# Reordering of the Vector engine's per-pair work in the first edge pass, with the message product split in two and the `red1` semaphore seeded

A Trainium2 kernel in raw Bass, reviewed for correctness before it was run.

## The reference

~~~python
import numpy as np
import jax
import jax.numpy as jnp
def _softmax(x, axis=-1):
    return jax.nn.softmax(x, axis=axis)
def _gelu(x):
    return jax.nn.gelu(x, approximate=True)
def _silu(x):
    return jax.nn.silu(x)
def _sigmoid(x):
    return jax.nn.sigmoid(x)
def _layernorm(x, axis=-1, eps=1e-05):
    m = jnp.mean(x, axis=axis, keepdims=True)
    v = jnp.var(x, axis=axis, keepdims=True)
    return (x - m) / jnp.sqrt(v + eps)
def _scatter_add(tgt, idx, src, axis=0):
    return tgt.at[idx].add(src)
def _segment_sum(src, seg, n):
    return jax.ops.segment_sum(src, seg, n)
kernel_name = 'mk_gnn_resnorm_d2_gnn_r16_25a2c8'
def setup_inputs(seed: int=0):
    np.random.seed(seed)
    _w = jnp.asarray
    def _rec_inputs():
        import jax
        import jax.numpy as jnp
        _gk = jax.random.key(seed)
        x = -0.0003713 + 1 * jax.random.normal(jax.random.fold_in(_gk, 1), (3125, 256), jnp.float32)
        _s = jax.random.randint(jax.random.fold_in(_gk, 2), (50000,), 0, 3125, jnp.int32)
        _d = jax.random.randint(jax.random.fold_in(_gk, 3), (50000,), 0, 3125, jnp.int32)
        _loop = jnp.arange(3125, dtype=jnp.int32)
        src = jnp.concatenate([_s, _d, _loop])
        dst = jnp.concatenate([_d, _s, _loop])
        _o = jnp.argsort(dst, stable=True)
        src = src[_o]
        dst = dst[_o]
        return (x, src, dst)
    x, src, dst = _rec_inputs()
    def _L0_gnn_setup():
        import jax, jax.numpy as jnp
        import numpy as np
        import math
        N_NODES = 3125
        N_EDGES = 100000
        C = 256
        H = 8
        HD = C // H
        def _layernorm(x, g, b, eps=1e-05):
            mu = jnp.mean(x, axis=-1, keepdims=True)
            var = jnp.mean(jnp.square(x - mu), axis=-1, keepdims=True)
            return (x - mu) * jax.lax.rsqrt(var + eps) * g + b
        key = jax.random.key(seed)
        ks = jax.random.split(key, 16)
        s = 0.02
        d = {'feat': jax.random.normal(ks[0], (N_NODES, C), jnp.float32), 'edge_src': jax.random.randint(ks[1], (N_EDGES,), 0, N_NODES), 'edge_dst': jax.random.randint(ks[2], (N_EDGES,), 0, N_NODES), 'Wq': jax.random.normal(ks[3], (C, C), jnp.float32) * s, 'bq': jnp.zeros((C,), jnp.float32), 'Wk': jax.random.normal(ks[4], (C, C), jnp.float32) * s, 'bk': jnp.zeros((C,), jnp.float32), 'Wv': jax.random.normal(ks[5], (C, C), jnp.float32) * s, 'bv': jnp.zeros((C,), jnp.float32), 'Wp': jax.random.normal(ks[6], (C, C), jnp.float32) * s, 'bp': jnp.zeros((C,), jnp.float32), 'ln_g': jnp.ones((C,), jnp.float32), 'ln_b': jnp.zeros((C,), jnp.float32), 'W1': jax.random.normal(ks[7], (4 * C, C), jnp.float32) * s, 'b1': jnp.zeros((4 * C,), jnp.float32), 'W2': jax.random.normal(ks[8], (C, 4 * C), jnp.float32) * s, 'b2': jnp.zeros((C,), jnp.float32)}
        return d
    _L0_gnn_all = _L0_gnn_setup()
    _L0_gnn_in = {k: v for k, v in _L0_gnn_all.items() if k in ('Wq', 'bq', 'Wk', 'bk', 'Wv', 'bv', 'Wp', 'bp', 'ln_g', 'ln_b', 'W1', 'b1', 'W2', 'b2')}
    del _L0_gnn_all
    def _L1_gnn_setup():
        import jax, jax.numpy as jnp
        import numpy as np
        N_NODES = 625
        N_EDGES = 20000
        D_IN = 256
        D_OUT = 256
        NEG_SLOPE = 0.2
        key = jax.random.key(seed)
        ks = jax.random.split(key, 8)
        feature = jax.random.normal(ks[0], (N_NODES, D_IN), dtype=jnp.float32)
        src = jax.random.randint(ks[1], (N_EDGES,), 0, N_NODES, dtype=jnp.int32)
        dst = jax.random.randint(ks[2], (N_EDGES,), 0, N_NODES, dtype=jnp.int32)
        s = 1.0 / np.sqrt(D_IN)
        W_s = jax.random.normal(ks[3], (D_OUT, D_IN), dtype=jnp.float32) * s
        W_t = jax.random.normal(ks[4], (D_OUT, D_IN), dtype=jnp.float32) * s
        W_attn = jax.random.normal(ks[5], (1, D_OUT), dtype=jnp.float32) * (1.0 / np.sqrt(D_OUT))
        W_fc = jax.random.normal(ks[6], (D_OUT, D_IN), dtype=jnp.float32) * s
        b_fc = jnp.zeros((D_OUT,), dtype=jnp.float32)
        return {'feature': feature, 'src': src, 'dst': dst, 'W_s': W_s, 'W_t': W_t, 'W_attn': W_attn, 'W_fc': W_fc, 'b_fc': b_fc}
    _L1_gnn_all = _L1_gnn_setup()
    _L1_gnn_in = {k: v for k, v in _L1_gnn_all.items() if k in ('W_s', 'W_t', 'W_attn', 'W_fc', 'b_fc')}
    del _L1_gnn_all
    return {'x': x, 'src': src, 'dst': dst, 'L0_gnn_Wq': _L0_gnn_in['Wq'], 'L0_gnn_bq': _L0_gnn_in['bq'], 'L0_gnn_Wk': _L0_gnn_in['Wk'], 'L0_gnn_bk': _L0_gnn_in['bk'], 'L0_gnn_Wv': _L0_gnn_in['Wv'], 'L0_gnn_bv': _L0_gnn_in['bv'], 'L0_gnn_Wp': _L0_gnn_in['Wp'], 'L0_gnn_bp': _L0_gnn_in['bp'], 'L0_gnn_ln_g': _L0_gnn_in['ln_g'], 'L0_gnn_ln_b': _L0_gnn_in['ln_b'], 'L0_gnn_W1': _L0_gnn_in['W1'], 'L0_gnn_b1': _L0_gnn_in['b1'], 'L0_gnn_W2': _L0_gnn_in['W2'], 'L0_gnn_b2': _L0_gnn_in['b2'], 'L1_gnn_W_s': _L1_gnn_in['W_s'], 'L1_gnn_W_t': _L1_gnn_in['W_t'], 'L1_gnn_W_attn': _L1_gnn_in['W_attn'], 'L1_gnn_W_fc': _L1_gnn_in['W_fc'], 'L1_gnn_b_fc': _L1_gnn_in['b_fc']}
def reference(x, src, dst, L0_gnn_Wq, L0_gnn_bq, L0_gnn_Wk, L0_gnn_bk, L0_gnn_Wv, L0_gnn_bv, L0_gnn_Wp, L0_gnn_bp, L0_gnn_ln_g, L0_gnn_ln_b, L0_gnn_W1, L0_gnn_b1, L0_gnn_W2, L0_gnn_b2, L1_gnn_W_s, L1_gnn_W_t, L1_gnn_W_attn, L1_gnn_W_fc, L1_gnn_b_fc):
    import jax
    import jax.numpy as jnp
    def _L0_gnn_ref(feat, edge_src, edge_dst, Wq, bq, Wk, bk, Wv, bv, Wp, bp, ln_g, ln_b, W1, b1, W2, b2):
        import jax, jax.numpy as jnp
        import numpy as np
        import math
        N_NODES = 3125
        N_EDGES = 100000
        C = 256
        H = 8
        HD = C // H
        def _layernorm(x, g, b, eps=1e-05):
            mu = jnp.mean(x, axis=-1, keepdims=True)
            var = jnp.mean(jnp.square(x - mu), axis=-1, keepdims=True)
            return (x - mu) * jax.lax.rsqrt(var + eps) * g + b
        n = feat.shape[0]
        q = (feat @ Wq.T + bq).reshape(n, H, HD)
        k = (feat @ Wk.T + bk).reshape(n, H, HD)
        v = (feat @ Wv.T + bv).reshape(n, H, HD)
        score = jnp.einsum('ehd,ehd->eh', q[edge_dst], k[edge_src])
        score = jnp.clip(score / math.sqrt(HD), -10.0, 10.0)
        smax = jax.ops.segment_max(score, edge_dst, num_segments=n)
        smax = jnp.where(jnp.isfinite(smax), smax, 0.0)
        ex = jnp.exp(score - smax[edge_dst])
        den = jax.ops.segment_sum(ex, edge_dst, num_segments=n)
        alpha = ex / den[edge_dst]
        wv = jax.ops.segment_sum(alpha[:, :, None] * v[edge_src], edge_dst, num_segments=n).reshape(n, C)
        y = wv @ Wp.T + bp
        x = feat + y
        h = _layernorm(x, ln_g, ln_b)
        h = jax.nn.gelu(h @ W1.T + b1, approximate=False) @ W2.T + b2
        return x + h
    def _L1_gnn_ref(feature, src, dst, W_s, W_t, W_attn, W_fc, b_fc):
        import jax, jax.numpy as jnp
        import numpy as np
        N_NODES = 625
        N_EDGES = 20000
        D_IN = 256
        D_OUT = 256
        NEG_SLOPE = 0.2
        n = feature.shape[0]
        proj_s = feature @ W_s.T
        proj_t = feature @ W_t.T
        z = proj_s[src] + proj_t[dst]
        z = jnp.where(z >= 0, z, NEG_SLOPE * z)
        e = (z @ W_attn.T)[:, 0]
        m = jax.ops.segment_max(e, src, num_segments=n)
        m = jnp.where(jnp.isfinite(m), m, 0.0)
        e_exp = jnp.exp(e - m[src])
        denom = jax.ops.segment_sum(e_exp, src, num_segments=n)
        alpha = e_exp / denom[src]
        msg = feature[src] * alpha[:, None]
        agg = jax.ops.segment_sum(msg, dst, num_segments=n)
        return agg @ W_fc.T + b_fc
    x = _layernorm(x + _L0_gnn_ref(x, src, dst, L0_gnn_Wq, L0_gnn_bq, L0_gnn_Wk, L0_gnn_bk, L0_gnn_Wv, L0_gnn_bv, L0_gnn_Wp, L0_gnn_bp, L0_gnn_ln_g, L0_gnn_ln_b, L0_gnn_W1, L0_gnn_b1, L0_gnn_W2, L0_gnn_b2), axis=-1)
    x = _layernorm(x + _L1_gnn_ref(x, src, dst, L1_gnn_W_s, L1_gnn_W_t, L1_gnn_W_attn, L1_gnn_W_fc, L1_gnn_b_fc), axis=-1)
    return x
_drawn_inputs = setup_inputs
def setup_inputs(seed=0):
    import zlib
    import numpy as np
    out = dict(_drawn_inputs(seed))
    spreads = {'L0_gnn_bq': (0.0, 0.8),
     'L0_gnn_bk': (0.0, 0.8),
     'L0_gnn_bv': (0.0, 0.319),
     'L0_gnn_bp': (0.0, 0.1),
     'L0_gnn_ln_g': (1.0, 0.6),
     'L0_gnn_ln_b': (0.0, 0.8),
     'L0_gnn_b1': (0.0, 0.348),
     'L0_gnn_b2': (0.0, 0.1),
     'L1_gnn_b_fc': (0.0, 0.1)}
    factors = {'L0_gnn_Wq': 8.0, 'L0_gnn_Wk': 8.0, 'L0_gnn_Wv': 5.967}
    for name, (base, spread) in spreads.items():
        noise = np.random.default_rng([zlib.crc32(name.encode()), seed]).standard_normal(out[name].shape)
        drawn = base * np.exp(spread * noise) if base else spread * noise
        out[name] = jnp.asarray(drawn.astype(out[name].dtype))
    for name, factor in factors.items():
        out[name] = (out[name] * factor).astype(out[name].dtype)
    return out
~~~

## The kernel before

This version passed the check below.

Parts that the change does not touch are left out, as marked.

~~~python
from contextlib import ExitStack
import numpy as np
import concourse.bass as bass
from concourse import mybir
ALU = mybir.AluOpType
ACT = mybir.ActivationFunctionType
AX = mybir.AxisListType.X
F32 = mybir.dt.float32
BF16 = mybir.dt.bfloat16
I32 = mybir.dt.int32
I16 = mybir.dt.int16
P = 128
N_NODES = 3125
C = 256
H = 8
HD = C // H
FF = 4 * C
KC = C // P
NF = FF // P
E_DRAWN = 50000
N_EDGES = 2 * E_DRAWN + N_NODES
W = -(-N_NODES // P)
NP = W * P
FAKE = NP - 1
T = -(-N_EDGES // P)
TB = -(-T // P)
TPAD = TB * P
WN = N_NODES // W
G = 30
S = 10
THIRDS = G // S
PAIRS = G // 2
SLOTS = S // 2
FLIGHT = 5
AHEAD = 9
LEAD = 5
RING = 3
R = 2 * RING
HALVES = G // R
LOWS = 4
BLOCKS = -(-T // G)
PARTS = 3
PIECE = G // PARTS
SPAN = 2 * R
LOOKED = THIRDS * SPAN
STREAM = (R, R, R)
VISITS = 678
LOW = 512
CW = C + 2
ROW = CW + C
NB = 5
ROOM = W * 3 * CW // 2
BATCHES = W // NB
SETTLED = -(-(BATCHES - 1) * NB * P // WN)
EARLIEST = -(-NB * P // WN)
EPS = 1e-5
SLOPE = 0.2
CLIP = 10.0 * float(HD) ** 0.5
SCORE_SCALE = 1.0 / float(HD) ** 0.5
FAR = 3.0e38
FAR_NODE = 100000.0
SPREAD = 60.0
assert W % NB == 0 and TPAD >= T + 2 * G and G == THIRDS * S and WN * W == N_NODES and VISITS > W * BLOCKS + 2
def build(nc, io):
    ctx = ExitStack()
    with ctx:
        def sb(name, shape, dt=F32):
            return ctx.enter_context(nc.sbuf_tensor("sb_" + name, shape, dt))
        def psum(name, shape, dt=F32):
            return ctx.enter_context(nc.psum_tensor("ps_" + name, shape, dt))
        def sem(name):
            return ctx.enter_context(nc.semaphore(name))
        def dram(name, shape, dt=F32):
            return nc.dram_tensor(name, shape, dt, kind="Internal").ap()
# ... lines 75 to 205 left out
        hid = stage[:, 0:4, :].rearrange("p (b f) n -> p b (f n)", b=2).rearrange("p b (f n) -> p b f n", n=P)
        def batch_rows(region, at):
            return region[:, at:at + NB * C].rearrange("p (s c) -> p s c", s=NB)
        B = NB * C
# ... lines 210 to 320 left out
        QKV = [
# ... lines 322 to 324 left out
        SMALL = [
# ... lines 326 to 329 left out
        CONSTS = [
# ... lines 331 to 339 left out
        CONST_ALL = 16 * len(CONSTS)
        FIELDS = {"tile": (0, T - 1), "node": (1, N_NODES - WN), "parity": (2, 1)}
# ... lines 342 to 366 left out
        def landed(eng, L, total, v, p):
            eng.wait_ge(gathered[p], (v + total) * 32 + 32 if L else v * 32 + 32)
        def pair(p):
            return slice(2 * (p % FLIGHT), 2 * (p % FLIGHT) + 2)
        def half(h):
            return slice(h * R, (h + 1) * R)
        def later(v, p):
            return (v, p) if p < PAIRS else (v + 1, p - PAIRS)
        def chunk(p):
# ... lines 376 to 382 left out
        STREAMED = [[p for p in range(PAIRS) if streamed(p) and chunk(p) == c] for c in range(THIRDS)]
        GATHERED = [[p for p in range(PAIRS) if not streamed(p) and chunk(p) == c] for c in range(THIRDS)]
        EARLY = (PAIRS + 1) // 2
# ... lines 386 to 393 left out
        NV_ORDER = tiles("st0", 0) + tiles("mv0", 0) + [("rs0", 0)] + tiles("h", 0)
        NA_ORDER = tiles("hT", 0)
        NT_ORDER = tiles("hT", 0)
        NP_ORDER = [(name, it) for it in range(BATCHES) for name in ("xy", "xm", "xr", "xrb")]
# ... lines 398 to 406 left out
        NVS, NAS, NTS, NPS = counted(NV_ORDER), counted(NA_ORDER), counted(NT_ORDER), counted(NP_ORDER)
        NDS = steps(["acc", "shift", "den0", "den1", "den2", "agg"])
        DGS = steps(["shift", "dst", "gathered", "streamed"])
        ND = len(NDS)
        GVS = steps(["agg", "y0", "y1", "st", "mv", "rs", "out"])
        GV = len(GVS)
        GAS = steps(["aggT", "sqrt"])
        GA = len(GAS)
        GTS = steps(["aggT", "y"])
        GT = len(GTS)
        FVS = steps(["iota", "dsum", "den0", "den1", "den2", "recip0", "rest0", "recip1", "rest1", "recip2", "lane", "hi", *(f"feat{i}" for i in range(NB))])
# ... lines 418 to 421 left out
        ZS = steps(["dots", "low", "masked", "kept", "added"])
        DS = steps(["ex", "part0", "left1", "part1", "left2", "part2"])
# ... lines 424 to 455 left out
        GRAPH = [(src_i[:], io["src"]), (dst_i[:], io["dst"]), (dst_rows, io["dst_r"].rearrange("(b p) e -> p b e", p=P)),
                 (src_rows, io["src_r"].rearrange("(b p) e -> p b e", p=P)),
                 (block_rows, io["dst_r"][0:BLOCKS * G, :].rearrange("(k t) e -> k (t e)", t=PIECE))]
        GRAPH_ALL = 16 * len(GRAPH)
        TABLES = {"blocks": 24, "linked": 53, "past": 55, "read": 56}
        @block.sync
        def _(sp):
# ... lines 463 to 479 left out
            def edge_pass(L):
# ... lines 481 to 540 left out
                def run():
                    sp.wait_ge(part_out, all_parts)
                    if L == 0:
                        visit(0)
                        visit(1)
                        with sp.Fori(0, total - 2) as u:
                            visit(sp.snap(u + 2), u)
                        sp.wait_ge(slots_free[0], total * PAIRS + 6)
                        sp.sem_inc(sp_seen, 1)
                        sp.wait_ge(y_stored, most_stored(sp) * 16 + 1)
# ... lines 551 to 554 left out
                        products_out(visit_before(sp))
                        sp.wait_ge(slots_free[0], total * PAIRS + PAIRS)
                        sp.sem_inc(sp_seen, 1)
                        load_inputs(3)
# ... lines 559 to 582 left out
            sp.dma_start(y_rows[N_NODES:NP, :].unsqueeze(0),
                         zeros[:, 0:C].unsqueeze(1).broadcast_to([1, NP - N_NODES, C])).then_inc(y_clear, 16)
            first_parts, first_pass = edge_pass(0)
            first_parts()
# ... lines 587 to 618 left out
            for c in range(THIRDS):
                sp.wait_ge(x_out[c], total * 16 + 1)
                sp.sem_inc(sp_seen, 1)
            sp.wait_ge(slots_free[1], total * PAIRS + PAIRS)
            sp.sem_inc(sp_seen, 1)
            for i in range(NB):
# ... lines 625 to 631 left out
            def indices(tile, c):
                at, n = 2 * GATHERED[c][0], 2 * len(GATHERED[c])
                sp.dma_start(idx[:, at:at + n], io["src"][:, bass.ds(tile + at, n)]).then_inc(idx_in[2][c], 16)
            def features(v):
                node = visit_value(sp, "node", v)
# ... lines 637 to 662 left out
            def visit(v, earlier=None):
                fetch(v + 1)
                after, = value()
                for c in range(THIRDS):
# ... lines 667 to 669 left out
                    if GATHERED[c]:
                        indices(after, c)
                    sp.wait_ge(slots_free[2], v * PAIRS + PAIRS + STREAMED[c][-1] + 1)
                    sp.sem_inc(sp_seen, 1)
                    stream(after, c)
# ... lines 675 to 699 left out
        def _(pool):
# ... lines 701 to 711 left out
            def slot_free(L, v, p):
                pool.wait_ge(slots_free[L], v * PAIRS + p + 1)
                pool.sem_inc(pool_seen, 1)
            def expansions_seen(L, v, p):
# ... lines 716 to 747 left out
            for it in range(BATCHES):
# ... lines 749 to 753 left out
                pool.sem_inc(pool_seen, 1)
                pool.tensor_tensor(batch, batch, bp[:].unsqueeze(1).broadcast_to([P, NB, C]), ALU.add).then_inc(npl, 1)
                pool.wait_ge(npl, NPS["xm", it] + 1)
                pool.sem_inc(pool_seen, 1)
                pool.tensor_tensor(rows, rows, batch, ALU.add).then_inc(npl, 1)
                pool.wait_ge(npl, NPS["xr", it] + 1)
                pool.sem_inc(pool_seen, 1)
                pool.tensor_tensor(rows, rows, b2[:].unsqueeze(1).broadcast_to([P, NB, C]), ALU.add).then_inc(npl, 1)
            pool.wait_ge(proj_stored, 32 * W + 1)
            pool.wait_ge(x1_in, W // NB * 16 + 1)
# ... lines 764 to 777 left out
        def _(pe):
# ... lines 779 to 808 left out
            def expand(L, width, parity, v, p):
                if p == 0:
                    pe.wait_ge(node_in[L], v * 16 + 16)
                if p % RING == 0:
                    pe.wait_ge(hot_t[L], v * HALVES + p // RING + 2)
                if L == 0:
                    pe.wait_ge(mul1, v * PAIRS + p + 1)
                else:
                    pe.wait_ge(slots_free[1], v * PAIRS + p + 1 + PAIRS - RING)
                for i in (0, 1):
                    into = px[:, p % FLIGHT, i * C:i * C + width] if L == 0 else px[:, 2 * (p % RING) + i, 0:width]
                    mm = pe.matmul(into, hots_t[:, 2 * p + i, :], flat(visit_rows[:, bass.ds(parity, 1), 0:width]), start=True, stop=True)
                mm.then_inc(expd[L], 1)
            def sum_pair(v, p, earlier):
                pe.wait_ge(hot[0], v * PAIRS + p + 4)
                pe.wait_ge(slots_free[0], v * PAIRS + p + 1 + PAIRS)
                if p == 0:
                    pe.wait_ge(opened, v + 1)
# ... lines 827 to 847 left out
            fetch, value = visit_registers(pe, "pe0", "parity")
            def visits(v, earlier=None, last=False):
                parity, = value()
                for p in range(PAIRS):
# ... lines 852 to 964 left out
            def sum_rows(v, p):
# ... lines 966 to 971 left out
                for i in (0, 1):
                    mm = pe.matmul(into, weights[:, 2 * p + i, :], x_slots(p)[:, i, :], start=(i == 0 and p % EARLY == 0), stop=True,
                                   skip_group_check=True)
                mm.then_inc(slots_free[2], 1)
            def look(v):
                pe.wait_ge(low_hot, v + 1)
# ... lines 978 to 1017 left out
        def _(act):
# ... lines 1019 to 1042 left out
            def node_distances(L, v, h):
                act.wait_ge(drow_in[L][h], v * 16 + 16)
                act.wait_ge(expd[L], v * PAIRS + (h + 1) * RING)
                act.sem_inc(act_seen, 1)
                act.activation(hots_t[:, half(h), :], drow[:, h], ACT.Abs, bias=nn_tab[:, bass.ds(v, 1)]).then_inc(far[L], 1)
# ... lines 1048 to 1050 left out
            def edge_distances(t0, v, p):
                act.wait_ge(hot[0], v * PAIRS + p + 1)
                act.sem_inc(act_seen, 1)
                for i, j in enumerate(flight(p)):
                    ins = act.activation(away[:, j, :], iota_w[:], ACT.Abs, bias=ndst_f[:, bass.ds(t0 + (2 * p + i), 1)])
                ins.then_inc(far_e, 1)
            def edge_onehots(v, p):
                act.wait_ge(far_e, v * PAIRS + p + 1)
                act.wait_ge(summed, v * PAIRS + p + 1 + FLIGHT - RING)
                act.activation(onehot[:, places(p), :], away[:, places(p), :], ACT.Relu, bias=1.0, scale=-1.0).then_inc(hot[0], 1)
            def exps(v, p):
                act.wait_ge(clp1, v * PAIRS + p + 1)
                act.wait_ge(summed, v * PAIRS + p + 1)
                act.activation(sums_in[:, pair(p), C:C + H], score[:, p % FLIGHT], ACT.Exp, scale=SCORE_SCALE).then_inc(exp1, 1)
            def window_nodes(v, earlier=None):
                if earlier is not None:
# ... lines 1067 to 1077 left out
            fetch, value = visit_registers(act, "act", "tile")
            def visits(v, earlier=None, last=False):
                t0, = value()
                for p in range(PAIRS):
# ... lines 1082 to 1128 left out
            def h_copied(it, s):
                after_pe("hT", it, s)
                for c in range(KC):
                    ins = act.activation(hT[:, s, c, :], tbank[s % 2][:, c * P:(c + 1) * P], ACT.Identity, bias=lnb[:, c:c + 1], scale=lng[:, c:c + 1])
                ins.then_inc(na, 1)
            for s in range(NB):
                h_copied(0, s)
            for it in range(BATCHES):
                more = it + 1 < BATCHES
                for s in range(NB):
# ... lines 1139 to 1141 left out
                    for f in range(NF):
                        ins = act.activation(hid[:, s % 2, f, :], px[:, 2 * (s % 2) + f // 4, (f % 4) * P:(f % 4 + 1) * P], ACT.Gelu, bias=b1[:, f:f + 1])
                    ins.then_inc(na, 1)
                if more:
                    first_roots(it + 1)
# ... lines 1147 to 1186 left out
        def _(dve):
# ... lines 1188 to 1196 left out
            def qkv_rows(first, end):
                for i in range(first, end):
                    it, s, b = i // NB, i % NB, 2 + 2 * (i % 2)
                    dve.wait_ge(xt_used, i + 1)
                    dve.sem_inc(dve_seen, 1)
                    dve.wait_ge(kv_stored[s], it * 16 + 1)
                    dve.tensor_tensor(stage[:, s, :], px[:, b, :], bqkv[:, 0:2 * C], ALU.add).then_inc(kv_row_ready, 1)
# ... lines 1204 to 1212 left out
            dve.wait_ge(tables, 4)
            lo_b = tile_lo[:].unsqueeze(1).broadcast_to([P, W, TB])
            hi_b = tile_hi[:].unsqueeze(1).broadcast_to([P, W, TB])
            dve.tensor_tensor(hit2[:, 0], lo_b, tcon[:, 1], ALU.is_le).then_inc(tables, 1)
            dve.tensor_tensor(hit2[:, 1], hi_b, tcon[:, 0], ALU.is_ge).then_inc(tables, 1)
            dve.wait_ge(tables, 6)
            dve.tensor_tensor(hit[:], hit2[:, 0], hit2[:, 1], ALU.mult).then_inc(tables, 1)
            dve.wait_ge(tables, 7)
            dve.tensor_tensor(hit2[:], hit[:].unsqueeze(1).broadcast_to([P, 2, W, TB]), tcon[:, 2:4], ALU.mult).then_inc(tables, 1)
            dve.wait_ge(tables, 8)
            dve.tensor_reduce(span[:], hit2[:], AX, ALU.max).then_inc(tables, 1)
# ... lines 1224 to 1240 left out
            n = 20
            def link(ins):
                nonlocal n
                n += 1
                ins.then_inc(tables, 1)
                dve.wait_ge(tables, n)
            qkv_rows(2, 3)
# ... lines 1248 to 1278 left out
            link(dve.tensor_tensor_scan(wf[:, 2], wf[:, 1], wf[:, 3], 0.0, ALU.add, ALU.add))
            link(dve.tensor_scalar(wf[:, 4, 0:1], by_block[0:1, 0:1], float(BLOCKS), None, ALU.mult))
            link(dve.scalar_tensor_tensor(out=wf[:, 4, 1:2], in0=wf[:, 2, W - 1:W], scalar=by_block[0:1, 1:2], in1=wf[:, 4, 0:1], op0=ALU.mult, op1=ALU.add))
            link(dve.tensor_copy(vtot[:, 0:1], wf[:, 4, 1:2]))
            link(dve.tensor_tensor(vtot[:, 1:5], wf[:, 4, 1:2].broadcast_to([1, 4]), before_end[:], ALU.subtract))
            link(dve.tensor_scalar(wf[:, 3], wf[:, 1], -float(G), None, ALU.mult))
            link(dve.tensor_tensor(wf[:, 3], wf[:, 3], wf[:, 0], ALU.subtract))
            link(dve.tensor_tensor(wf[:, 3, 0:W - 1], wf[:, 3, 0:W - 1], wf[:, 0, 1:W], ALU.add))
            assert n == TABLES["linked"], n
            dve.wait_ge(tab_pe, 2)
            link(dve.tensor_copy(cols[0:W - 1, :], pn[0:W - 1, 0:2]))
            link(dve.tensor_scalar(past[0:W - 1], visit[0:W - 1], cols[0:W - 1, 0:1], None, ALU.is_ge))
            assert n == TABLES["past"], n
            qkv_rows(5, 6)
            dve.wait_ge(tab_pe, 3)
            dve.tensor_scalar(n_tab[:, 0:LOW], pa[:, 0:LOW], by_block[:, 1:2], float(WN), ALU.mult, ALU.mult)
            dve.scalar_tensor_tensor(out=past[0:1, 0:LOW], in0=visit[0:1, 0:LOW], scalar=float(G), in1=px[0:1, 0, 0:LOW], op0=ALU.mult, op1=ALU.add)
            dve.scalar_tensor_tensor(out=past[0:1, LOW:VISITS], in0=visit[0:1, LOW:VISITS], scalar=float(G), in1=px[0:1, 1, 0:VISITS - LOW],
                                     op0=ALU.mult, op1=ALU.add)
            link(dve.tensor_scalar(n_tab[:, LOW:VISITS], pn[:, 2 * LOW - VISITS:LOW], by_block[:, 1:2], float(WN), ALU.mult, ALU.mult))
            link(dve.scalar_tensor_tensor(out=n_tab[:, 0:BLOCKS], in0=block_n[:, 0], scalar=by_block[:, 0:1], in1=n_tab[:, 0:BLOCKS], op0=ALU.mult, op1=ALU.add))
            qkv_rows(6, 7)
            link(dve.tensor_scalar(past[0:1, :], past[0:1, :], wf[:, 0, 0:1], float(T - 1), ALU.add, ALU.min))
            link(dve.tensor_scalar(past[0:1, :], past[0:1, :], by_block[0:1, 1:2], None, ALU.mult))
            link(dve.tensor_scalar(excess[0:1, 0:BLOCKS], visit[0:1, 0:BLOCKS], by_block[0:1, 0:1], float(G), ALU.mult, ALU.mult))
            link(dve.tensor_tensor(past[0:1, 0:BLOCKS], past[0:1, 0:BLOCKS], excess[0:1, 0:BLOCKS], ALU.add))
            dve.tensor_copy(vtab[:, VISITS:2 * VISITS], n_tab[0:1, :])
            dve.tensor_scalar(nn_tab[:], n_tab[:], -1.0, lanes[:, 1:2], ALU.mult, ALU.add)
            link(dve.tensor_copy(vtab[:, 0:VISITS], past[0:1, :]))
            dve.sem_inc(vtab_done, 1)
            qkv_rows(7, 8)
            dve.tensor_copy(short_early, dst_rows).then_inc(short_set, 1)
            dve.tensor_scalar(src_rows, src_rows, P - 1, None, ALU.bitwise_and).then_inc(lo_set, 1)
            dve.wait_ge(lo_set, 1)
            dve.tensor_copy(lo_early, src_rows).then_inc(lo_set, 1)
            qkv_rows(8, W)
            dve.wait_ge(qkv_out, 2 * W + 1)
            dve.sem_inc(dve_seen, 1)
            dve.wait_ge(part_out, BATCHES * 16 + 1)
            dve.scalar_tensor_tensor(out=moved[:, 1:VISITS], in0=n_tab[:, 0:VISITS - 1], scalar=lanes[:, 0:1], in1=n_tab[:, 1:VISITS],
                                     op0=ALU.add, op1=ALU.subtract).then_inc(moved_set, 1)
            dve.wait_ge(moved_set, 1)
            dve.sem_inc(q_ready, 1)
            total = visit_count(dve)
            dve.sem_inc(summed, FLIGHT)
            dve.sem_inc(opened, 1)
            dve.sem_inc(mul1, FLIGHT)
            dve.sem_inc(slots_free[0], PAIRS)
            dve.sem_inc(slots_free[1], PAIRS)
            dve.sem_inc(expd[0], PAIRS)
            dve.sem_inc(wp_act, 1)
            dve.sem_inc(expd[1], PAIRS)
            dve.sem_inc(dpe, HALVES)
            dve.sem_inc(proj_stored, 1)
            dve.sem_inc(y_stored, 1)
            def products(v, p):
                dve.wait_ge(expd[0], v * PAIRS + p + 1 + PAIRS)
                landed(dve, 0, total, v, p)
                dve.tensor_tensor(prod[:, p % 3].rearrange("p (j c) -> p j c", j=2), px[:, p % FLIGHT, :].rearrange("p (j c) -> p j c", j=2),
                                  kv_pairs[p][:, :, 0:C], ALU.mult).then_inc(mul1, 1)
            def scores(v, p):
                dve.wait_ge(mul1, v * PAIRS + p + 1 + FLIGHT)
                dve.tensor_reduce(score[:, p % FLIGHT], prod[:, p % 3].rearrange("p (j h d) -> p j h d", j=2, h=H), AX, ALU.add).then_inc(red1, 1)
            def clipped(v, p):
                dve.wait_ge(red1, v * PAIRS + p + 1)
                dve.scalar_tensor_tensor(out=score[:, p % FLIGHT], in0=score[:, p % FLIGHT], scalar=CLIP,
                                         in1=floor[:].rearrange("p (j h) -> p j h", j=2), op0=ALU.min, op1=ALU.max).then_inc(clp1, 1)
            def messages(v, p):
                dve.wait_ge(exp1, v * PAIRS + p + 1)
                dve.tensor_tensor(sums_in[:, pair(p), 0:C].rearrange("p j (h d) -> p j h d", h=H),
                                  kv_pairs[p][:, :, C:2 * C].rearrange("p j (h d) -> p j h d", h=H),
                                  sums_in[:, pair(p), C:C + H].unsqueeze(3).broadcast_to([P, 2, H, HD]),
                                  ALU.mult).then_inc(slots_free[0], 1)
            def sums_kept(v):
                dve.wait_ge(summed, v * PAIRS + EARLY + FLIGHT)
                dve.tensor_copy(agg[:], pa[:, 0:C + H]).then_inc(opened, 1)
            def finish(v, step):
                if step == "acc":
                    dve.wait_ge(opened, v + 2)
                    dve.wait_ge(summed, v * PAIRS + PAIRS + FLIGHT)
                    dve.tensor_tensor(agg[:], agg[:], px[:, FLIGHT, 0:C + H], ALU.add).then_inc(nd, 1)
                    dve.tensor_scalar(shift_hot[:], iota[:], moved[:, bass.ds(v + 1, 1)], None, ALU.is_equal).then_inc(nd, 1)
                if step == "den0":
                    dve.wait_ge(nd, v * ND + NDS["acc"])
                    dve.tensor_scalar(den[:, 0], agg[:, C:C + H], 0.0, None, ALU.is_equal).then_inc(nd, 1)
                if step == "den1":
                    dve.wait_ge(nd, v * ND + NDS["den0"])
                    dve.tensor_tensor(den[:, 1], den[:, 0], agg[:, C:C + H], ALU.add).then_inc(nd, 1)
                if step == "den2":
                    dve.wait_ge(nd, v * ND + NDS["den1"])
                    dve.reciprocal(den[:, 2], den[:, 1]).then_inc(nd, 1)
                if step == "agg":
                    dve.wait_ge(nd, v * ND + NDS["den2"])
                    dve.tensor_tensor(normed.rearrange("p (h d) -> p h d", h=H), agg[:, 0:C].rearrange("p (h d) -> p h d", h=H),
                                      den[:, 2].unsqueeze(2).broadcast_to([P, H, HD]), ALU.mult).then_inc(nd, 1)
            FINISH = ["acc", "den0", "den1", "den2", "agg"]
            def visits(v, earlier=None, last=False):
                for p in range(PAIRS):
                    if earlier is not None and 1 <= p <= len(FINISH):
                        finish(earlier, FINISH[p - 1])
                    if p + 3 < PAIRS or not last:
                        clipped(*later(v, p + 3))
                    if p + 6 < PAIRS or not last:
                        products(*later(v, p + 6))
                    if p + 4 < PAIRS or not last:
                        scores(*later(v, p + 4))
                    messages(v, p)
                    if p == EARLY + 2:
                        sums_kept(v)
            for p in range(6):
                if p >= 3:
                    clipped(0, p - 3)
                products(0, p)
                if p >= 2:
                    scores(0, p - 2)
            visits(0)
            with dve.Fori(0, total - 2) as u:
                visits(dve.snap(u + 1), u)
            visits(last_visit(dve), visit_before(dve), last=True)
            dve.sem_inc(nv, 1)
            dve.sem_inc(ndot, 1)
            dve.sem_inc(x1_in, 1)
            def first_statistics(it):
                dve.wait_ge(npl, NPS["xm", it] + 1)
                for s in range(NB):
                    dve.bn_stats(stats0[:, s], y_rooms[it][:, s]).then_inc(nv, 1)
                for s in range(NB):
                    dve.wait_ge(nv, NVS["st0", it, s] + 1)
                    dve.sem_inc(dve_seen, 1)
                    dve.bn_aggr(mv0[:, s], stats0[:, s]).then_inc(nv, 1)
            def first_norm(it):
                dve.wait_ge(na0, it + 1)
                dve.reciprocal(rstd0[:, 1, :], rstd0[:, 0, :]).then_inc(nv, 1)
                dve.wait_ge(nv, NVS["rs0", it] + 1)
                for s in range(NB):
                    dve.tensor_scalar(h0[:, s], y_rooms[it][:, s], mv0[:, s, 0:1], rstd0[:, 1, s:s + 1], ALU.subtract, ALU.mult).then_inc(nv, 1)
            finish(last_visit(dve), "acc")
            first_statistics(0)
            for step in FINISH[1:]:
                finish(last_visit(dve), step)
            first_norm(0)
            def sums_out_of(it, s):
                dve.wait_ge(nt, NTS["mlp", it, s])
                dve.tensor_tensor(xs[:, s], px[:, 4 + s % 2, 0:C], x_rooms[it][:, s], ALU.add).then_inc(nv, 1)
            for it in range(BATCHES):
                more = it + 1 < BATCHES
                if more:
                    first_statistics(it + 1)
                dve.wait_ge(npl, NPS["xrb", it] + 1)
                for s in range(3):
                    sums_out_of(it, s)
                if more:
# ... lines 1431 to 1436 left out
                for s in range(NB):
                    dve.wait_ge(nv, NVS["st1", it, s] + 1)
                    dve.sem_inc(dve_seen, 1)
                    dve.bn_aggr(mv[:, s], stats[:, s]).then_inc(nv, 1)
                dve.wait_ge(na, NAS["sqrt1", it])
                dve.reciprocal(rstd[:, 1, :], rstd[:, 0, :]).then_inc(nv, 1)
                dve.wait_ge(nv, NVS["rs1", it] + 1)
                if it == 0:
                    dve.wait_ge(y_stored, total * 16 + 1)
                    dve.sem_inc(dve_seen, 1)
                dve.wait_ge(x1_in, it * 16 + 1)
                for s in range(NB):
# ... lines 1449 to 1463 left out
            dve.wait_ge(part_out, 2 * (W // NB) * 16 + 1)
            dve.tensor_copy(low_iota, iota_b[:].unsqueeze(2).broadcast_to([P, P, G]))
            dve.tensor_copy(iota_j, iota_b[:, 0:W].unsqueeze(2).broadcast_to([P, W, G])).then_inc(fv, 1)
            dve.wait_ge(fv, FVS["iota"])
            def weighed(v, step):
                def done(name):
                    dve.wait_ge(dsplit, v * len(DS) + DS[name])
                if step == "high":
                    t0 = visit_value(dve, "tile", v)
                    dve.tensor_tensor(hi_hot, iota_j, src_hib[:, bass.ds(t0, G)].unsqueeze(1).broadcast_to([P, W, G]), ALU.is_equal).then_inc(dh, 1)
                if step == "ex":
                    dve.wait_ge(den_ex, v + 1)
# ... lines 1476 to 1484 left out
                if step.startswith("low"):
# ... lines 1486 to 1488 left out
                    dve.tensor_tensor(lo_hot[:, some], low_iota[:, some],
                                      src_lob[:, bass.ds(t0, G)].unsqueeze(1).broadcast_to([P, P // LOWS, G]), ALU.is_equal)
                if step in ("spread0", "spread1", "spread2"):
                    a = int(step[-1])
                    done(f"part{a}")
                    dve.wait_ge(dh, v + 1)
                    ins = dve.tensor_tensor(hi_ex[:, a], hi_hot, ex_parts[:, a].unsqueeze(1).broadcast_to([P, W, G]), ALU.mult)
                    if a == 2:
                        ins.then_inc(dv, 1)
            WEIGHED = {0: ["low0"], 1: ["low1"], 2: ["high"], 3: ["ex", "low2"], 4: ["part0"], 5: ["spread0", "left1"], 6: ["part1", "low3"],
                       7: ["left2", "spread1"], 8: ["part2"], 9: ["spread2"]}
            def scored(v, earlier=None, second=False):
                t0 = visit_value(dve, "tile", v)
                attn_high = attn_hi[:] if earlier is None or second else attn_bank
                def rows(p):
                    dve.wait_ge(expd[1], v * PAIRS + p + 1 + PAIRS)
                    landed(dve, 1, total, v, p)
                    dve.tensor_tensor(zbuf[:, pair(p), 0:C], px[:, places(p), 0:C], proj_slots(p)[:, :, 0:C], ALU.add)
                    dve.tensor_tensor(low_dots[:, :, 2 * p:2 * p + 2].rearrange("p c j -> p j c"), px[:, places(p), C:CW],
                                      proj_slots(p)[:, :, C:CW], ALU.add).then_inc(slots_free[1], 1)
                def attend(p):
                    dve.wait_ge(slots_free[1], v * PAIRS + p + 1 + PAIRS)
                    for i in (0, 1):
                        ins = dve.scalar_tensor_tensor(out=prod[:, p % 3, i * C:i * C + C], in0=zbuf[:, 2 * (p % FLIGHT) + i, 0:C], scalar=0.0, in1=attn_high,
                                                       op0=ALU.max, op1=ALU.mult, accum_out=dots[:, 0, 2 * p + i:2 * p + i + 1])
                    if p == PAIRS - 1:
                        ins.then_inc(zs, 1)
                rows(0)
                for p in range(PAIRS):
# ... lines 1518 to 1523 left out
                    if second and p == 2:
                        dve.wait_ge(shift_pe, 2)
                        dve.tensor_scalar(shift[:], pa[:, P:P + 1], -1.0, None, ALU.mult).then_inc(shift_set, 1)
                    if earlier is not None:
                        for step in WEIGHED.get(p, []):
                            weighed(earlier, step)
                def at(name):
                    return v * len(ZS) + ZS[name]
                dve.wait_ge(zs, at("dots"))
                dve.tensor_tensor(dots[:, 1], dots[:, 0], low_dots[:, 0], ALU.add).then_inc(zs, 1)
                dve.wait_ge(zs, at("low"))
                dve.tensor_tensor(dots[:, 2], dots[:, 1], low_dots[:, 1], ALU.mult).then_inc(zs, 1)
                dve.tensor_copy(kept, low_dots[:, 1]).then_inc(zs, 1)
                dve.wait_ge(zs, at("kept"))
                if earlier is None:
                    dve.tensor_reduce(top[:, 0:1], dots[:, 2], AX, ALU.max).then_inc(shift_set, 1)
                some = e_all[:, bass.ds(t0, G)]
                dve.tensor_tensor(some, some, dots[:, 2], ALU.add).then_inc(zs, 1)
                dve.wait_ge(zs, at("added"))
                dve.sem_inc(dve_seen, 1)
            scored(0)
            scored(1, 0, second=True)
            dve.tensor_copy(attn_bank, attn_hi[:]).then_inc(shift_set, 1)
            dve.wait_ge(shift_set, 4)
            dve.sem_inc(dve_seen, 1)
            with dve.Fori(0, total - 2) as u:
                scored(dve.snap(u + 2), dve.snap(u + 1))
            for c in range(THIRDS):
                dve.wait_ge(x_out[c], total * 16 + 1)
                dve.sem_inc(dve_seen, 1)
            last = last_visit(dve)
            for step in ("low0", "low1", "low2", "low3", "high", "ex", "part0", "spread0", "left1", "part1", "spread1", "left2", "part2", "spread2"):
                weighed(last, step)
            dve.memset(e_all[:, T:TPAD], -FAR).then_inc(sv, 1)
            dve.tensor_reduce(rng[:, 0:1], e_all[:, 0:T], AX, ALU.max).then_inc(ev, 1)
# ... lines 1559 to 1561 left out
            dve.wait_ge(dpe, total * HALVES + HALVES)
            dve.sem_inc(dve_seen, 1)
            dve.tensor_reduce(dsum[:], pn[:, 0:3 * W].rearrange("p (a w) -> p w a", a=3), AX, ALU.add).then_inc(fv, 1)
            dve.wait_ge(ep, 1)
# ... lines 1566 to 1575 left out
            with dve.If_ne(slow, 0):
# ... lines 1577 to 1617 left out
                by_lane = node_max_all.rearrange("p (w n) -> p w n", n=P)
                dve.tensor_tensor(by_lane, by_lane, ident[:].unsqueeze(1).broadcast_to([P, W, P]), ALU.mult).then_inc(sv, 1)
                dve.wait_ge(sv, NP * 11 + 9)
                dve.tensor_reduce(dsum[:], by_lane, AX, ALU.add).then_inc(sv, 1)
# ... lines 1622 to 1637 left out
            dve.tensor_copy(lane, lanes[:, 0:1]).then_inc(fv, 1)
            dve.tensor_copy(hi_iota, iota_b[:, 0:W].unsqueeze(1).broadcast_to([P, 3, W])).then_inc(fv, 1)
            dve.wait_ge(fv, FVS["hi"])
            dve.wait_ge(ea, 1)
# ... lines 1642 to 1644 left out
            def high_onehots(v):
                t0 = dve.value_load(vtab[0:1, bass.ds(v, 1)], min_val=0, max_val=T - 1)
                high = src_hib[:, bass.ds(t0, LOOKED)].rearrange("p (c j) -> p c j", c=THIRDS)[:, :, 0:R]
                for c in range(THIRDS):
                    ins = dve.tensor_tensor(hi_g[:, c].rearrange("p (j n) -> p j n", j=R),
                                            hi_iota.rearrange("p a w -> p (a w)").unsqueeze(1).broadcast_to([P, R, 3 * W]),
                                            high[:, c].unsqueeze(2).broadcast_to([P, R, 3 * W]), ALU.is_equal)
                ins.then_inc(hi_set, 1)
            def reciprocals(v):
                dve.wait_ge(hi_set, v + 1)
# ... lines 1655 to 1664 left out
            def output(v):
                def at(name):
                    return v * GV + GVS[name]
                dve.wait_ge(gt, v * GT + GTS["y"])
                dve.tensor_tensor(sums_out, pn[:, C:2 * C], bfc[:], ALU.add).then_inc(gv, 1)
                dve.wait_ge(gv, at("y0"))
                dve.sem_inc(dve_seen, 1)
                dve.wait_ge(x1_row_in, v * 16 + 16)
                dve.tensor_tensor(sums_out, sums_out, x1_rows, ALU.add).then_inc(gv, 1)
                dve.wait_ge(gv, at("y1"))
                dve.bn_stats(stats[:, 0], sums_out).then_inc(gv, 1)
                dve.wait_ge(gv, at("st"))
                dve.sem_inc(dve_seen, 1)
                dve.bn_aggr(mv[:, 0], stats[:, 0]).then_inc(gv, 1)
                dve.wait_ge(ga, v * GA + GAS["sqrt"])
                dve.reciprocal(rstd[:, 1, 0:1], rstd[:, 0, 0:1]).then_inc(gv, 1)
                dve.wait_ge(gv, at("rs"))
                dve.sem_inc(dve_seen, 1)
                dve.wait_ge(out_stored, v * 16 + 1)
                dve.tensor_scalar(out_stage, sums_out, mv[:, 0, 0:1], rstd[:, 1, 0:1], ALU.subtract, ALU.mult).then_inc(gv, 1)
            def sums(v, earlier=None):
# ... lines 1686 to 1694 left out
                def weighted(pairs):
                    for p in pairs:
                        for j in (2 * p, 2 * p + 1):
                            ins = dve.tensor_scalar(weights[:, j, :], iota_n[:], dst_g[:, j:j + 1], ex_g[:, j:j + 1], ALU.is_equal, ALU.mult)
                        ins.then_inc(hot[1], 1)
                weighted(range(EARLY))
                if earlier is not None:
# ... lines 1702 to 1707 left out
                reciprocals(v + 1)
                dve.wait_ge(slots_free[2], v * PAIRS + EARLY + PAIRS)
                dve.tensor_copy(agg[:, 0:C], pa[:, 0:C]).then_inc(early_added, 1)
            def late_added(v):
                dve.wait_ge(early_added, v + 2)
                dve.wait_ge(slots_free[2], (v + 1) * PAIRS + PAIRS)
                dve.tensor_tensor(agg[:, 0:C], agg[:, 0:C], late, ALU.add).then_inc(gv, 1)
            low_onehots(0)
            high_onehots(0)
            for i in range(NB):
                some = slice(i * W // NB, (i + 1) * W // NB)
                dve.wait_ge(x1_back[i], 16)
                dve.tensor_tensor(feats[:, some, :], x1[:, some, :], denom[:, 2, some].unsqueeze(2).broadcast_to([P, W // NB, C]), ALU.mult).then_inc(fv, 1)
            reciprocals(0)
            sums(0)
# ... lines 1723 to 1727 left out
INPUTS = ["src", "dst", "dst_r", "src_r", "x", "xt", "wqkv", "bqkv", "wp", "bp", "lng", "lnb", "w1", "b1", "w2", "b2",
# ... lines 1729 to 1748 left out
def kernel(x, src, dst, L0_gnn_Wq, L0_gnn_bq, L0_gnn_Wk, L0_gnn_bk, L0_gnn_Wv, L0_gnn_bv, L0_gnn_Wp, L0_gnn_bp,
# ... lines 1750 to 1776 left out
    io = {k: nc.dram_tensor(f"in_{k}", arrays[f"in_{k}"].shape, mybir.dt.from_np(arrays[f"in_{k}"].dtype), kind="ExternalInput").ap()
          for k in INPUTS}
    io["out"] = nc.dram_tensor("out", (N_NODES, C), F32, kind="ExternalOutput").ap()
# ... lines 1780 to 1782 left out
~~~

## The change

In the first edge pass the Vector engine runs products, scores, clips and messages for different pairs in one loop. The change spreads dependent instructions further apart: products goes first, the message multiply becomes one instruction per tile, and clip and score reduction sit between the two halves. Products now precedes the clip whose wait used to guard the `prod` ring, so it gets its own wait on `red1`. That semaphore is seeded with `RING` so the first three products pass, and the clip's target moves up by the same amount.

~~~diff
--- before.py
+++ after.py
@@ -1320,8 +1320,9 @@
             dve.wait_ge(moved_set, 1)
             dve.sem_inc(q_ready, 1)
             total = visit_count(dve)
             dve.sem_inc(summed, FLIGHT)
+            dve.sem_inc(red1, RING)
             dve.sem_inc(opened, 1)
             dve.sem_inc(mul1, FLIGHT)
             dve.sem_inc(slots_free[0], PAIRS)
             dve.sem_inc(slots_free[1], PAIRS)
@@ -1331,25 +1332,30 @@
             dve.sem_inc(dpe, HALVES)
             dve.sem_inc(proj_stored, 1)
             dve.sem_inc(y_stored, 1)
             def products(v, p):
+                dve.wait_ge(red1, v * PAIRS + p + 1)
+                dve.sem_inc(dve_seen, 1)
                 dve.wait_ge(expd[0], v * PAIRS + p + 1 + PAIRS)
                 landed(dve, 0, total, v, p)
                 dve.tensor_tensor(prod[:, p % 3].rearrange("p (j c) -> p j c", j=2), px[:, p % FLIGHT, :].rearrange("p (j c) -> p j c", j=2),
                                   kv_pairs[p][:, :, 0:C], ALU.mult).then_inc(mul1, 1)
             def scores(v, p):
                 dve.wait_ge(mul1, v * PAIRS + p + 1 + FLIGHT)
                 dve.tensor_reduce(score[:, p % FLIGHT], prod[:, p % 3].rearrange("p (j h d) -> p j h d", j=2, h=H), AX, ALU.add).then_inc(red1, 1)
             def clipped(v, p):
-                dve.wait_ge(red1, v * PAIRS + p + 1)
+                dve.wait_ge(red1, v * PAIRS + p + 1 + RING)
                 dve.scalar_tensor_tensor(out=score[:, p % FLIGHT], in0=score[:, p % FLIGHT], scalar=CLIP,
                                          in1=floor[:].rearrange("p (j h) -> p j h", j=2), op0=ALU.min, op1=ALU.max).then_inc(clp1, 1)
-            def messages(v, p):
-                dve.wait_ge(exp1, v * PAIRS + p + 1)
-                dve.tensor_tensor(sums_in[:, pair(p), 0:C].rearrange("p j (h d) -> p j h d", h=H),
-                                  kv_pairs[p][:, :, C:2 * C].rearrange("p j (h d) -> p j h d", h=H),
-                                  sums_in[:, pair(p), C:C + H].unsqueeze(3).broadcast_to([P, 2, H, HD]),
-                                  ALU.mult).then_inc(slots_free[0], 1)
+            def messages(v, p, i):
+                if i == 0:
+                    dve.wait_ge(exp1, v * PAIRS + p + 1)
+                at = 2 * (p % FLIGHT) + i
+                ins = dve.tensor_tensor(sums_in[:, at, 0:C].rearrange("p (h d) -> p h d", h=H),
+                                        kv_pairs[p][:, i, C:2 * C].rearrange("p (h d) -> p h d", h=H),
+                                        sums_in[:, at, C:C + H].unsqueeze(2).broadcast_to([P, H, HD]), ALU.mult)
+                if i:
+                    ins.then_inc(slots_free[0], 1)
             def sums_kept(v):
                 dve.wait_ge(summed, v * PAIRS + EARLY + FLIGHT)
                 dve.tensor_copy(agg[:], pa[:, 0:C + H]).then_inc(opened, 1)
             def finish(v, step):
@@ -1375,15 +1381,16 @@
             def visits(v, earlier=None, last=False):
                 for p in range(PAIRS):
                     if earlier is not None and 1 <= p <= len(FINISH):
                         finish(earlier, FINISH[p - 1])
+                    if p + 6 < PAIRS or not last:
+                        products(*later(v, p + 6))
+                    messages(v, p, 0)
                     if p + 3 < PAIRS or not last:
                         clipped(*later(v, p + 3))
-                    if p + 6 < PAIRS or not last:
-                        products(*later(v, p + 6))
                     if p + 4 < PAIRS or not last:
                         scores(*later(v, p + 4))
-                    messages(v, p)
+                    messages(v, p, 1)
                     if p == EARLY + 2:
                         sums_kept(v)
             for p in range(6):
                 if p >= 3:
~~~

## The check

The check is the build for the chip, then a run in the instruction-level simulator with its race detector on. The run must end, and the outputs must be finite and agree with the reference within bounds. The ways it can end:

A. it passes
B. a data race: two accesses to the same memory (SBUF, PSUM or DRAM) that nothing orders, a PSUM bank conflict among them
C. a semaphore race: a wait that different increments can meet, or an increment or clear that is not ordered with a wait and can change what the wait sees
D. deadlock or hang: instructions wait on each other for ever, whether the build finds the cycle, the simulator stops, or the run times out
E. NaN or inf turns up in an output or on the way
F. wrong values: finite, but they differ from the reference by more than the check allows
G. a read of memory that was never written or still holds another tile's data, or an access out of bounds
H. the build refuses the kernel: no space, an operand or instruction that the hardware rules do not allow, or a check of the builder such as low-precision accumulation
I. the chip stops the program with an error

## The review, before the run

Pairs are numbered globally below, k = 15v + p. `PAIRS` = 15 divides by 3 and by 5, so `p % 3` and `p % FLIGHT` continue across visits.

**`prod`, three slots.** `products(k)` overwrites what `scores(k-3)` reads. Previously `clipped(p+3)` waited on `red1` just before `products(p+6)`; that order is gone. The replacement is `dve.wait_ge(red1, v * PAIRS + p + 1)` with seed 3. Count k+1 means k-2 reductions are complete, 0 to k-3, which is exactly the needed set. Scores still wait on `mul1` for their product.

**`red1` counts.** Products 0, 1 and 2 need 1, 2 and 3, met by the seed. In the prologue `products(0,3)` needs 4; `scores(0,0)` is issued at p = 2. `products(0,5)` needs 6; `scores(0,2)` is issued at p = 4. In the loop `products(p+6)` needs `scores(p+3)`, issued in the previous iteration. `clipped(k)` waits for k+1+3, the same reduction as before. The seed and the reductions come from one engine in program order, as with `mul1`. The last visit still clips pair 14, so the last reduction is awaited before the second pass reuses `prod`.

**`score`, five slots.** `scores(p+4)` overwrites the slot of pair p-1, which ScalarE reads in `exps`. `messages(p-1, 0)` waited for that `exp1`, and `messages(p, 0)` now precedes the reduction as well. Clip and reduction in one iteration use neighbouring slots.

**`sums_in`.** `at = 2 * (p % FLIGHT) + i` matches `pair(p)`. The first half waits on `exp1`; the second follows on the same engine. Reuse is covered because `exps` waits on `summed` for pair k-5 before raising `exp1`. Only i = 1 increments `slots_free[0]`, once per pair, so all totals hold. In-order completion covers i = 0, as in `rows` and `weighted`, where only the last of several instructions increments.

**Implied order for others.** When `slots_free[0]` reports pair p, products to p+6, clips to p+3 and scores to p+4 are complete, as before. SP's waits `total * PAIRS + 6` and `total * PAIRS + PAIRS` therefore keep their meaning. Only `mul1` for p+6 no longer implies `clp1` for p+3. The shown users of `mul1` are `expand` and `scores`; `expand` protects a `px` bank and needs no clip.

**PSUM.** `px` still has the pairing `expd[0]` / `mul1`: `expand(k)` waits for product k-5. `sums_kept` and `finish` keep their places and waits. There is no new bank sharing.

**Shapes and build.** `[P, H]` with `unsqueeze(2)` broadcast to `[P, H, HD]` matches both rearranged operands, as in the "agg" step. The third wait in products is split off by `sem_inc(dve_seen, 1)`, a pattern already used before further waits. The new waits use the same kind of expression in v. The extra `dve_seen` increments number under a thousand. Arithmetic and dtypes are unchanged.

**Deadlock, the least trusted place.** VectorE now blocks in `products(p+6)` with clips done only to p+2, formerly p+3. A cycle would need `expand(p+6)` or the gather for pair p+6, which `products(p+6)` also waits for in `landed`, to depend on ScalarE work queued behind `exps(p+3)`. The ScalarE and TensorE loop bodies are partly hidden. `sum_pair(p)` must already come after `expand(p+6)` on TensorE, because the old code also ran `products(p+6)` before `messages(p)`. So at most sums to p-1 precede it, and their messages are issued. For node one-hots, `AHEAD = 9` suggests they are built well before that point, though the lines that use it are not shown. `messages(p,0)` needs `exps(p)`, whose clip was issued three iterations earlier. `finish` at p = 1 to 5 sees the same completed work as before. No cycle is visible.

Chances: A 89%, B 3%, C 1.5%, D 4%, E 0.3%, F 0.8%, G 0.4%, H 0.8%, I 0.2%.

Forecast: A

## The result

The version passed the check.

## An earlier try

An earlier version of this change failed with a data race:

~~~text
RaceCondition: Single-core race (core 0)
WRITE(sb_prod) without proper synchronization with prior op READ(sb_prod) which is DVE instruction #142, but this WRITE is only synchronized with DVE instructions through #139.
Prior Instruction I-7268 : DVE TensorReduce wait:S[mul1]>=9 out=[dt.float32@sb_score_set+48:[[80, 128], [1, 16]]] in=[dt.float32@sb_prod_set:[[1536, 128], [32, 16], [1, 32]]] op=AluOpType.add axis=AxisListType.X  update:S[red1]++1
Current Instruction I-7271 : DVE TensorTensor wait:S[gathered6]>=32 out=[dt.float32@sb_prod_set:[[1536, 128], [1, 512]]] in=[dt.float32@ps_px_set+512:[[3072, 128], [1, 512]], dt.float32@sb_slots_set:[[3096, 128], [512, 2], [1, 256]]] op=AluOpType.mult  update:S[mul1]++1
~~~

From that version to this one:

~~~diff
--- before.py
+++ after.py
@@ -1315,38 +1315,41 @@
             dve.wait_ge(qkv_out, 2 * W + 1)
             dve.sem_inc(dve_seen, 1)
             dve.wait_ge(part_out, BATCHES * 16 + 1)
             dve.scalar_tensor_tensor(out=moved[:, 1:VISITS], in0=n_tab[:, 0:VISITS - 1], scalar=lanes[:, 0:1], in1=n_tab[:, 1:VISITS],
                                      op0=ALU.add, op1=ALU.subtract).then_inc(moved_set, 1)
             dve.wait_ge(moved_set, 1)
             dve.sem_inc(q_ready, 1)
             total = visit_count(dve)
             dve.sem_inc(summed, FLIGHT)
+            dve.sem_inc(red1, RING)
             dve.sem_inc(opened, 1)
             dve.sem_inc(mul1, FLIGHT)
             dve.sem_inc(slots_free[0], PAIRS)
             dve.sem_inc(slots_free[1], PAIRS)
             dve.sem_inc(expd[0], PAIRS)
             dve.sem_inc(wp_act, 1)
             dve.sem_inc(expd[1], PAIRS)
             dve.sem_inc(dpe, HALVES)
             dve.sem_inc(proj_stored, 1)
             dve.sem_inc(y_stored, 1)
             def products(v, p):
+                dve.wait_ge(red1, v * PAIRS + p + 1)
+                dve.sem_inc(dve_seen, 1)
                 dve.wait_ge(expd[0], v * PAIRS + p + 1 + PAIRS)
                 landed(dve, 0, total, v, p)
                 dve.tensor_tensor(prod[:, p % 3].rearrange("p (j c) -> p j c", j=2), px[:, p % FLIGHT, :].rearrange("p (j c) -> p j c", j=2),
                                   kv_pairs[p][:, :, 0:C], ALU.mult).then_inc(mul1, 1)
             def scores(v, p):
                 dve.wait_ge(mul1, v * PAIRS + p + 1 + FLIGHT)
                 dve.tensor_reduce(score[:, p % FLIGHT], prod[:, p % 3].rearrange("p (j h d) -> p j h d", j=2, h=H), AX, ALU.add).then_inc(red1, 1)
             def clipped(v, p):
-                dve.wait_ge(red1, v * PAIRS + p + 1)
+                dve.wait_ge(red1, v * PAIRS + p + 1 + RING)
                 dve.scalar_tensor_tensor(out=score[:, p % FLIGHT], in0=score[:, p % FLIGHT], scalar=CLIP,
                                          in1=floor[:].rearrange("p (j h) -> p j h", j=2), op0=ALU.min, op1=ALU.max).then_inc(clp1, 1)
             def messages(v, p, i):
                 if i == 0:
                     dve.wait_ge(exp1, v * PAIRS + p + 1)
                 at = 2 * (p % FLIGHT) + i
                 ins = dve.tensor_tensor(sums_in[:, at, 0:C].rearrange("p (h d) -> p h d", h=H),
                                         kv_pairs[p][:, i, C:2 * C].rearrange("p (h d) -> p h d", h=H),
                                         sums_in[:, at, C:C + H].unsqueeze(2).broadcast_to([P, H, HD]), ALU.mult)
~~~

## Which parts matter

Each of these was run through the same check:

- the change without its part at lines 1324 to 1324 (from `dve.sem_inc(opened, 1)`) of the kernel before: deadlocked ("DeadlockException: Deadlock detected! / simulate(): machine quiescent with 13 timeline(s) still parked — deadlock: /   core 0 I-1857: parked on SemWait { wait: SyncWait { sync_type: semaphore, id: 184, ant_name: Some("expd0"), wait_mode: sem_ge_reg, wait_value: None, wait_reg: Some("Pool_tmp_1854") }, receive_overhead_ns: 8 }")
- the change without its part at lines 1335 to 1335 (from `dve.wait_ge(expd[0], v * PAIRS + p + 1 + PAIRS)`) of the kernel before: failed with a data race ("RaceCondition: Single-core race (core 0) / WRITE(sb_prod) without proper synchronization with prior op READ(sb_prod) which is DVE instruction #142, but this WRITE is only synchronized with DVE instructions through #139. / Prior Instruction I-7269 : DVE TensorReduce wait:S[mul1]>=9 out=[dt.float32@sb_score_set+48:[[80, 128], [1, 16]]] in=[dt.float32@sb_prod_set:[[1536, 128], [32, 16], [1, 32]]] op=AluOpType.add axis=AxisListType.X  update:S[red1]++1")

## Why

The riskiest place is the three-slot `prod` ring. `products(k)` writes slot k % 3, which `scores(k-3)` reads. Before the change, `clipped(k-3)` stood just before `products(k)` and waited on `red1` for that reduction, so the product was ordered by a wait that belonged to another step. The change moves products ahead of the clip, and that cover goes away.

The earlier try shows the loss. Its read waits on `mul1` >= 9. Scores wait for k + 1 + `FLIGHT`, so this is `scores(0, 3)`. Its write reads `px` at +512, slot 1 of five, and `prod` slot 0, which fits `products(0, 6)`. In code order `scores(0, 3)` is the last step of the six-step prologue, and `products(0, 6)` opens `visits(0)`. The latest wait on `red1` before that write is in `clipped(0, 2)`, which covers only `scores(0, 2)`. That agrees with "only synchronized with DVE instructions through #139".

The fix is `dve.wait_ge(red1, v * PAIRS + p + 1)` in products. With `dve.sem_inc(red1, RING)` the semaphore starts at 3, so the value k + 1 means k - 2 reductions are finished, the last being `scores(k-3)`. For `products(0, 6)` the target is 7: the seed of 3 plus the reductions 0 to 3. `PAIRS` = 15 divides by 3, so the rule holds across visits. With this wait and the `dve_seen` increment beside it removed, and the seed kept, the same race returned: the same reduction waiting on `mul1` >= 9 as the read, and a write to `sb_prod` again synchronized only through #139. The part of that message shown ends before it names the writing instruction. The seed alone orders nothing.

The seed is needed as well. Without it, `products(0, 0)` waits for `red1` >= 1. That wait stands first in the prologue. The first increment of `red1` comes from `scores(0, 0)`, two prologue steps later on the same engine, so it is never reached. The run without the seed deadlocked. The printed line names only a Pool wait on `expd0`, and the shown code fits it, though the Pool lines around that wait are left out: `expand` passes five pairs on the seed of `mul1` and then needs the first product.

The seed shifts every reader of the count, so `clipped` now waits for `v * PAIRS + p + 1 + RING`. Leaving the old target would make the wait in `clipped(k)` ask for only k - 2 reductions, not including its own. That slip was not run.

The five `score` slots stay ordered. `scores(p+4)` overwrites the slot of pair p - 1. The half `messages(p, 0)`, now placed before it, waits for `exp1` of pair p, so `exps(p-1)` has read the slot.

The split message keeps its counts. Both halves read exponentials that the one `exp1` wait at i == 0 covers, and only i == 1 increments `slots_free[0]`. That is still one per pair, so targets such as `total * PAIRS + 6` stand. Incrementing on both halves would double the count and free slots early; this was not run.

The passing run settles that VectorE, now one clip further behind when it blocks in `products(p+6)`, closes no cycle with TensorE and ScalarE on these inputs. Three things stay open. No run separates the `red1` wait from the `dve_seen` increment beside it, none removes the `+ RING` in `clipped`, and none shows whether the reordering is faster.

## On a chip

The pass does not show what the new order gains in time on a chip. The "VectorE: DVE Perf Modes" page of the Trainium skill reports measured stale reads between two consecutive Vector instructions with no semaphore; here products to scores, scores to clip and exps to messages each carry a wait, by the code. That the first message half has landed when the second one's increment fires rests on in-order completion, which no chip measurement shown settles for this case.

## The review in hindsight

The forecast was right. The deciding step was the count for `prod`: "Count k+1 means k-2 reductions are complete, 0 to k-3, which is exactly the needed set." It began by saying that the order formerly given by `clipped` "is gone", which is the race of the earlier try, and it checked that the seed lets products 0, 1 and 2 through, which is the deadlock of the run without the seed. Both runs confirm that the two added pieces are needed together.

The review put its least trust in a wait cycle among VectorE, TensorE and ScalarE. It argued soundly from the old order that `sum_pair(p)` must follow `expand(p+6)`, and marked where the hidden `AHEAD` lines kept it from closing the question. The run then closed it.

## What to carry to other kernels

When instructions are reordered, ask of each wait that moves which later instructions relied on it without naming it; a buffer ring may have been protected by another step's wait even on one engine. Give the moved writer its own wait, and count that the value it waits for covers the last reader of the slot. If that wait needs a seed so that the first trips pass, check that the seed, where the waiting engine itself issues it, is issued before the first wait, and shift the target of every other reader of the semaphore by the same amount.
